# A change to a kernel

A Trainium2 kernel in raw Bass. Each change is traced through the code before it is run; then its result is given, and at the end why.

## The reference

~~~python
import numpy as np
import jax
import jax.numpy as jnp
def _softmax(x, axis=-1):
    return jax.nn.softmax(x, axis=axis)
def _gelu(x):
    return jax.nn.gelu(x, approximate=True)
def _silu(x):
    return jax.nn.silu(x)
def _sigmoid(x):
    return jax.nn.sigmoid(x)
def _layernorm(x, axis=-1, eps=1e-05):
    m = jnp.mean(x, axis=axis, keepdims=True)
    v = jnp.var(x, axis=axis, keepdims=True)
    return (x - m) / jnp.sqrt(v + eps)
def _scatter_add(tgt, idx, src, axis=0):
    return tgt.at[idx].add(src)
def _segment_sum(src, seg, n):
    return jax.ops.segment_sum(src, seg, n)
kernel_name = 'mk_adj_resnorm_d2_adj_r2_3a7ebd'
def setup_inputs(seed: int=0):
    np.random.seed(seed)
    _w = jnp.asarray
    def _rec_inputs():
        import jax
        import jax.numpy as jnp
        _gk = jax.random.key(seed)
        x = 7.22e-05 + 1 * jax.random.normal(jax.random.fold_in(_gk, 1), (16, 512, 128), jnp.float32)
        _a = jax.random.bernoulli(jax.random.fold_in(_gk, 2), 0.03125, (512, 512))
        _a = jnp.logical_or(_a, jnp.swapaxes(_a, -1, -2))
        _a = jnp.logical_or(_a, jnp.eye(512, dtype=bool))
        _af = _a.astype(jnp.float32)
        _af = _af * jax.random.uniform(jax.random.fold_in(_gk, 3), (512, 512), jnp.float32, 0.05, 0.000976562)
        adj = _af
        return (x, adj)
    x, adj = _rec_inputs()
    def _L0_gnn_setup():
        import jax, jax.numpy as jnp
        import numpy as np
        N_STEPS = 8
        SPATIAL_SCALE = 1.0
        key = jax.random.key(seed)
        ks = jax.random.split(key, 6)
        B, N, D = (32, 512, 128)
        x = jax.random.normal(ks[0], (B, N, D), dtype=jnp.float32)
        adj_mx = jax.random.uniform(ks[1], (N, N), dtype=jnp.float32) / N
        alpha_train = jnp.ones((N,), dtype=jnp.float32)
        w = jnp.eye(D, dtype=jnp.float32) + 0.01 * jax.random.normal(ks[2], (D, D), dtype=jnp.float32)
        d = jax.random.uniform(ks[3], (D,), dtype=jnp.float32)
        fc_in_w = jax.random.normal(ks[4], (D, D), dtype=jnp.float32) * (1.0 / np.sqrt(D))
        fc_in_b = jnp.zeros((D,), dtype=jnp.float32)
        return {'x': x, 'adj_mx': adj_mx, 'alpha_train': alpha_train, 'w': w, 'd': d, 'fc_in_w': fc_in_w, 'fc_in_b': fc_in_b, 'vt': 0}
    _L0_gnn_all = _L0_gnn_setup()
    _L0_gnn_in = {k: v for k, v in _L0_gnn_all.items() if k in ('alpha_train', 'w', 'd', 'fc_in_w', 'fc_in_b')}
    del _L0_gnn_all
    def _L1_gnn_setup():
        import jax, jax.numpy as jnp
        import numpy as np
        B, N, IN_DIM, OUT_DIM, H = (2, 2048, 128, 128, 4)
        HEAD_DIM = OUT_DIM // H
        EDGE_P = 0.01
        key = jax.random.key(seed)
        k1, k2, k3 = jax.random.split(key, 3)
        h = jax.random.normal(k1, (B, N, IN_DIM), dtype=jnp.float32)
        W = jax.random.normal(k2, (IN_DIM, 3 * OUT_DIM), dtype=jnp.float32) / np.sqrt(IN_DIM)
        adj = (jax.random.uniform(k3, (N, N)) < EDGE_P).astype(jnp.float32)
        adj = jnp.maximum(adj, jnp.eye(N, dtype=jnp.float32))
        return {'h': h, 'W': W, 'adj': adj}
    _L1_gnn_all = _L1_gnn_setup()
    _L1_gnn_in = {k: v for k, v in _L1_gnn_all.items() if k in ('W',)}
    del _L1_gnn_all
    return {'x': x, 'adj': adj, 'L0_gnn_alpha_train': _L0_gnn_in['alpha_train'], 'L0_gnn_w': _L0_gnn_in['w'], 'L0_gnn_d': _L0_gnn_in['d'], 'L0_gnn_fc_in_w': _L0_gnn_in['fc_in_w'], 'L0_gnn_fc_in_b': _L0_gnn_in['fc_in_b'], 'L1_gnn_W': _L1_gnn_in['W']}
def reference(x, adj, L0_gnn_alpha_train, L0_gnn_w, L0_gnn_d, L0_gnn_fc_in_w, L0_gnn_fc_in_b, L1_gnn_W):
    import jax
    import jax.numpy as jnp
    def _L0_gnn_ref(x, adj_mx, alpha_train, w, d, fc_in_w, fc_in_b, vt):
        import jax, jax.numpy as jnp
        import numpy as np
        N_STEPS = 8
        SPATIAL_SCALE = 1.0
        x0 = jax.lax.stop_gradient(x)
        h = jnp.einsum('bnd,ed->bne', x, fc_in_w) + fc_in_b
        alph = jax.nn.sigmoid(alpha_train)[:, None]
        d_clamped = jnp.clip(d, 0.0, 1.0)
        w_eff = w * d_clamped @ w.T
        dt = jnp.float32(SPATIAL_SCALE / N_STEPS)
        def euler_step(h, _):
            ax = jnp.einsum('nm,bmd->bnd', adj_mx, h)
            f = alph * 0.5 * (ax - h) + h @ w_eff - h + x0
            return (h + dt * f, None)
        h, _ = jax.lax.scan(euler_step, h, None, length=N_STEPS)
        return h
    def _L1_gnn_ref(h, W, adj):
        import jax, jax.numpy as jnp
        import numpy as np
        B, N, IN_DIM, OUT_DIM, H = (2, 2048, 128, 128, 4)
        HEAD_DIM = OUT_DIM // H
        EDGE_P = 0.01
        Bn, Nn, _ = h.shape
        qkv = h @ W
        qkv = qkv.reshape(Bn, Nn, 3, H, HEAD_DIM).transpose(2, 0, 3, 1, 4)
        q, k, v = (qkv[0], qkv[1], qkv[2])
        mask = jnp.where(adj == 0, -jnp.inf, 0.0)
        scores = jnp.einsum('bhid,bhjd->bhij', q, k) / np.sqrt(HEAD_DIM) + mask
        attn = jax.nn.softmax(scores, axis=-1)
        out = jnp.einsum('bhij,bhjd->bhid', attn, v)
        return out.transpose(0, 2, 1, 3).reshape(Bn, Nn, OUT_DIM)
    x = _layernorm(x + _L0_gnn_ref(x, adj, L0_gnn_alpha_train, L0_gnn_w, L0_gnn_d, L0_gnn_fc_in_w, L0_gnn_fc_in_b, 0), axis=-1)
    x = _layernorm(x + _L1_gnn_ref(x, L1_gnn_W, adj), axis=-1)
    return x
_drawn_inputs = setup_inputs
def setup_inputs(seed=0):
    import zlib
    import numpy as np
    out = dict(_drawn_inputs(seed))
    spreads = {'L0_gnn_alpha_train': (1.0, 0.2), 'L0_gnn_fc_in_b': (0.0, 0.1)}
    factors = {}
    for name, (base, spread) in spreads.items():
        noise = np.random.default_rng([zlib.crc32(name.encode()), seed]).standard_normal(out[name].shape)
        drawn = base * np.exp(spread * noise) if base else spread * noise
        out[name] = jnp.asarray(drawn.astype(out[name].dtype))
    for name, factor in factors.items():
        out[name] = (out[name] * factor).astype(out[name].dtype)
    return out
~~~

## The kernel

This version passes the check below. Parts that the changes do not touch are left out, as marked.

~~~python
from contextlib import ExitStack
import concourse.bass as bass
from concourse import mybir
F32 = mybir.dt.float32
F32R = mybir.dt.float32r
ALU = mybir.AluOpType
ACT = mybir.ActivationFunctionType
B, N, D = 16, 512, 128
P = 128
NT = N // P
IPG = 2
NG = B // IPG
STEPS = 8
DT = 1.0 / STEPS
H = 4
HD = D // H
SCALE = HD ** -0.5
EPS = 1e-5
NEG = -1e30
SLOT = D + 2
RS = STEPS + 1
PW = 3
# ... lines 23 to 28 stand in the diff
L0_SPLIT = (("Z", 1), ("XT", 0), ("Z", 2), ("YT", 0), ("YT", 1))
UPB = len(L0_UNITS)
# ... lines 31 to 62 stand in the diff
    for kind, n, i in LATE_EVENTS if late else EVENTS:
        if late and kind == "S" and n == 1 and not (prep and j == 0):
            continue
        if kind == "HORNER":
            for piece, m in HORNER[n] if horner else ():
                yield piece, m, 0
        elif prep and kind in PREP_KINDS or att and kind in ATT_KINDS or end and kind in END_KINDS:
            yield kind, n, i
def run_iterations(eng, iteration):
# ... lines 72 to 81 left out
    iteration(NG, 1, False, False, True, True)
    iteration(NG + 1, 0, False, False, False, True)
def carry_waits(eng, passed):
    eng.sem_inc(passed, 1)
def gnn_kernel(nc, x, adj, alpha, w, d, fc_w, fc_b, w_qkv, out):
    with ExitStack() as ctx:
        def sb(name, shape, dt=F32):
            return ctx.enter_context(nc.sbuf_tensor(name, shape, dt))
        def sem(name):
# ... lines 91 to 96 stand in the diff
        Rl = sb("Rl", [P, RS, D], F32R)
        rb = sb("rb", [P, BLK, D], F32R)
        Wst = sb("Wst", [P, N], F32R)
        W_sb = sb("W_sb", [P, 3 * D])
# ... lines 101 to 112 left out
        YT = sb("YT", [P, N])
        u = sb("u", [P, NT, D])
        x1 = sb("x1", [P, NT, D])
        x1res = sb("x1res", [P, 2, NT, D])
        x1T = sb("x1T", [P, N])
        qh = sb("qh", [P, N], F32R)
# ... lines 119 to 135 stand in the diff
        rec = sb("rec", [P, H * NT])
        att = sb("att", [P, NT, D])
        y = sb("y", [P, NT, D])
        stats = sb("stats", [P, 2, NT, 6])
        mv = sb("mv", [P, 2, NT, 2])
        var = sb("var", [P, 2, NT])
# ... lines 142 to 160 stand in the diff
        in_qkv = sem("in_qkv")
        in_alpha = sem("in_alpha")
        c_ident = sem("c_ident")
        c_pool = sem("c_pool")
        dve_passed = sem("dve_passed")
        pool_passed = sem("pool_passed")
        c_pow = sem("c_pow")
        c_vec = sem("c_vec")
# ... lines 169 to 177 left out
        pt_lo = sem("pt_lo")
# ... lines 179 to 182 left out
        bias_mm = sem("bias_mm")
# ... lines 184 to 189 left out
        u_ev = sem("u_ev")
        l0_ev = [sem("l0_ev0"), sem("l0_ev1")]
        x_high = sem("x_high")
        x_split = sem("x_split")
        x1_done = sem("x1_done")
        x1_kept = sem("x1_kept")
# ... lines 196 to 207 stand in the diff
        c_ev = sem("c_ev")
        r_done = sem("r_done")
        z_done = sem("z_done")
        y_done = sem("y_done")
        y_out = sem("y_out")
        ln = [sem("ln1"), sem("ln2")]
        root = [sem("root1"), sem("root2")]
        C_FREE = 1
# ... lines 216 to 223 stand in the diff
            return UPB * it + L0_UNITS.index(piece)
        def l0_free(it, bank, count):
            return EPB[bank] * it + count
        def s_unit(a, h, i):
            return (a * H + h) * NT + i
# ... lines 229 to 232 left out
        def _(sp):
# ... lines 234 to 243 left out
            def iteration(g, j, horner, prep, attend, end):
                it = g * IPG + j
                if horner and not (is_last(g) and j == 1):
                    if not isinstance(it, int) or it > 0:
                        sp.wait_ge(l0_mm, l0_unit(it - 1, ("XT", 0)) + 1)
                        sp.wait_ge(x_split, it)
                    sp.dma_start(xin[:, 1 - j:2 - j, :, :], x_v[:, bass.ds(it + 1, 1)]).then_inc(xin_in[1 - j], 16)
                def store():
                    sp.wait_ge(y_done, it - END + 1)
                    sp.dma_start(out_v[:, bass.ds(it - END, 1)],
                                 y[:, :, :].rearrange("p (o t) d -> p o t d", o=1)).then_inc(y_out, 16)
# ... lines 255 to 276 stand in the diff
        def _(pool):
            nc.gpsimd.memset(ident[:, :], 0.0).then_inc(c_ident, 1)
            pool.wait_ge(c_ident, 1)
            nc.gpsimd.affine_select(out=ident[:, :], in_=ident[:, :], compare_op=ALU.not_equal, fill=1.0,
# ... lines 281 to 291 left out
            for i in range(PW):
                nc.gpsimd.memset(f(sel[:, i, :]).rearrange("p (h r) -> p h r", r=QUAD)[:, 0:3, i:RS:PW],
                                 1.0).then_inc(c_pool, 1)
            for t in range(NT):
                pool.wait_ge(p_hi, t + 1)
                nc.gpsimd.tensor_tensor(Pl[:, t, :], P_sb[:, t, :], f(Ph[:, t, :]),
                                        ALU.subtract).then_inc(p_lo, 1)
            def low_x(b, parity):
# ... lines 300 to 323 stand in the diff
            act.wait_ge(in_alpha, 16)
            nc.scalar.activation(rate[:, :], alph[:, :], ACT.Tanh, scale=0.5).then_inc(c_act, 1)
            for t in range(NT):
                act.wait_ge(p_sb, t + 1)
                nc.scalar.activation(Ph[:, t, :], P_sb[:, t, :], ACT.Copy).then_inc(p_hi, 1)
            def power_high(i, m):
                act.wait_ge(pt_mm, i * NT + m + 1)
                nc.scalar.activation(PTh[:, i, m, :], P_BANKS[m][:, :], ACT.Copy).then_inc(pt_hi, 1)
            for i in range(PW - 1):
# ... lines 333 to 340 left out
            act.wait_ge(bias_mm, 1)
            nc.scalar.activation(Wst[0:3 * QUAD, :], psM[0:3 * QUAD, :], ACT.Copy).then_inc(bias_hi, 1)
            for c in range(3):
                q0, q1 = 4 * c, min(4 * c + 4, RS)
                act.wait_ge(rt_mm, c + 1)
                nc.scalar.activation(Rh[:, q0:q1, :], R_BANKS[c][:, 0:(q1 - q0) * D].rearrange(
                    "p (q d) -> p q d", d=D), ACT.Copy).then_inc(rt_hi, 1)
            act.wait_ge(bias_mm, 2)
            nc.scalar.activation(rb[0:3 * QUAD, :, :], psM[0:3 * QUAD, 0:BLK * D].rearrange(
# ... lines 350 to 363 stand in the diff
                for kind, n, i in events(j, horner, prep, attend, end):
                    if kind == "XS":
                        if not (is_last(g) and j == 1):
                            split_x(1 - j, g + j + 1)
                    elif (kind, n) in L0_SPLIT:
                        act.wait_ge(l0_mm, l0_unit(it, (kind, n)) + 1)
                        bank = psL[L0_BANK[L0_UNITS.index((kind, n))]]
                        if kind == "YT":
                            high(bank[:, :].rearrange("p (t d) -> p t d", d=D), Yh[:, :, :]).then_inc(l0_hi, 1)
                        else:
                            high(bank[:, :], zh[:, n, :]).then_inc(l0_hi, 1)
                    elif (kind, n) in L0_UNITS:
                        act.wait_ge(l0_mm, l0_unit(it, (kind, n)) + 1)
                        bank = L0_BANK[L0_UNITS.index((kind, n))]
                        nc.scalar.activation(YT[:, :], psL[bank][:, :], ACT.Copy).then_inc(l0_ev[bank], 1)
                    elif kind == "UT":
                        act.wait_ge(ut_mm, p + 1)
                        if not isinstance(p, int) or p > 0:
                            act.wait_ge(x1_done, p)
                        nc.scalar.activation(u[:, :, :].rearrange("p t d -> p (t d)"), psL[1][:, :],
                                             ACT.Copy).then_inc(u_ev, 1)
                    elif kind == "X1T":
                        act.wait_ge(m_mm, MPB * p + 1)
                        nc.scalar.activation(x1T[:, :], psM[:, :], ACT.Copy).then_inc(m_ev, 1)
# ... lines 388 to 395 stand in the diff
                        act.wait_ge(m_mm, MPB * p + n + 1)
# ... lines 397 to 408 stand in the diff
            run_iterations(act, iteration)
        @block.tensor
        def _(pe):
            mm = nc.tensor.matmul
# ... lines 413 to 416 left out
            nc.tensor.transpose(psM[:, 0:D], w_sb[:, :], ident[:, :]).then_inc(c_pe, 1)
            pe.wait_ge(c_vec, 3)
            mm(psM[:, 0:D], wdT[:, :], wT[:, :], start=True, stop=True).then_inc(c_pe, 1)
            def recurrence(t):
                pe.wait_ge(rec_ev, t + 1)
                for c in range(t // 3 + 1):
                    k0, k1 = 3 * c, min(3 * c + 3, t + 1)
                    last = mm(R_BANKS[c][:, 0:(k1 - k0) * SLOT], Qm[:, :],
                              Rst[:, t % 2, 1 + k0:1 + k1, :], start=True, stop=True)
                last.then_inc(rec_mm, 1)
            def power(i, m):
                at = slice(m * P, (m + 1) * P)
# ... lines 429 to 440 left out
            for t in range(NT):
                pe.wait_ge(p_sb, t + 1)
                for m in range(NT):
                    last = nc.tensor.transpose(P_BANKS[m][:, t * P:(t + 1) * P],
# ... lines 445 to 458 left out
            for i in range(PW):
                for k in range(NT if i else 1):
                    for part in (PTh, PTl) if i else (spread,):
                        last = mm(psM[0:3 * QUAD, :], sel[:, i, 0:3 * QUAD],
                                  part[:, i - 1, k, :] if i else repeated(part[:, :], N // D),
                                  start=i == 0, stop=i == PW - 1 and k == NT - 1 and part is PTl)
            last.then_inc(bias_mm, 1)
            pe.wait_ge(bias_in, 2)
            for c in range(3):
                for q in range(4 * c, min(4 * c + 4, RS)):
                    last = nc.tensor.transpose(R_BANKS[c][:, (q - 4 * c) * D:(q - 4 * c + 1) * D],
                                               Rst[:, STEPS % 2, 1 + q, 0:D], ident[:, :])
                last.then_inc(rt_mm, 1)
            pe.wait_ge(bias_lo, 1)
# ... lines 473 to 478 stand in the diff
                bank = psL[1 if block != 1 else 0][:, :]
                mm(bank, rb[0:3 * QUAD, block, :], Wst[0:3 * QUAD, :], start=True, stop=False)
                for i in range(PW):
                    k = block * PW + i
                    if block == BLK - 1 and i == PW - 1:
                        pe.wait_ge(l0_ev[0], l0_free(it, 0, 2))
                    mm(bank, Rh[:, k, :], zh[:, i, :], start=False, stop=False)
                    mm(bank, Rh[:, k, :], zl[:, i, :], start=False, stop=False)
                    last = mm(bank, Rl[:, k, :], zh[:, i, :], start=False, stop=block == BLK - 1 and i == PW - 1)
                return last
            def apply_power(bank, high, low, i, fresh):
                for k in range(NT):
                    mm(bank[:, :], high[:, k, :], PTh[:, i, k, :], start=fresh and k == 0, stop=False)
# ... lines 492 to 505 stand in the diff
                for kind, n, i in events(j, horner, prep, attend, end):
                    if kind in ("X1T", "Q", "K", "V"):
                        pe.wait_ge(m_ev, MPB * p + n)
                    if kind == "XT":
                        pe.wait_ge(xin_in[j], 16 * (g + 1))
                        if not isinstance(it, int) or it > 0:
                            pe.wait_ge(u_ev, it)
                        for t in range(NT):
                            last = nc.tensor.transpose(psL[1][:, t * P:(t + 1) * P], xin[:, j, t, :], ident[:, :])
# ... lines 515 to 523 left out
                    elif kind == "C" and n == 2:
                        pe.wait_ge(l0_ev[1], l0_free(it, 1, 1))
                        if isinstance(it, int) and it == 0:
                            pe.wait_ge(bias_lo, 2)
                        coefficients(it, n).then_inc(l0_mm, 1)
                    elif kind == "C":
                        if n == 0:
                            pe.wait_ge(l0_ev[1], l0_free(it, 1, 3))
                        coefficients(it, n)
                    elif kind == "J":
                        if n == 0:
# ... lines 535 to 542 stand in the diff
                            pe.wait_ge(l0_ev[1], l0_free(p + 1, 1, 0))
                        elif n == 0:
                            pe.wait_ge(l0_ev[1], l0_free(it, 1, 2))
                        else:
                            pe.wait_ge(l0_ev[0], l0_free(it, 0, 3))
                        bank = psL[1] if kind == "UT" else psL[L0_BANK[L0_UNITS.index((kind, n))]]
                        for t in range(NT):
                            nodes = slice(t * P, (t + 1) * P)
                            last = nc.tensor.transpose(bank[:, nodes], YT[:, nodes], ident[:, :])
# ... lines 552 to 557 stand in the diff
                    elif kind in ("Q", "K"):
                        cols = slice(0, D) if kind == "Q" else slice(D, 2 * D)
                        mm(psM[:, :], W_sb[:, cols], x1T[:, :], start=True, stop=True).then_inc(m_mm, 1)
                    elif kind == "V":
                        cols = slice(2 * D, 3 * D)
                        for t in range(NT):
                            nodes = slice(t * P, (t + 1) * P)
# ... lines 565 to 595 stand in the diff
                            rows = slice(h * HD, (h + 1) * HD)
                            last = mm(psO[rows, :], V[:, j, n, rows], ET[:, h, n, :],
                                      start=n == 0, stop=n == NT - 1)
                        if n == NT - 1:
                            last.then_inc(o_mm, 1)
                    elif kind == "CB":
                        pe.wait_ge(o_ev, e + 1)
                        for t in range(NT):
                            last = nc.tensor.transpose(psO[:, t * P:(t + 1) * P],
# ... lines 605 to 608 left out
        def _(dve):
            V_ = nc.vector
# ... lines 611 to 666 left out
            for h in range(3):
                k_cols = bass.AP(x1res, bcols.offset + h * QUAD,
                                 [list(bcols.ap[0]), [3 * QUAD + PW, BLK], [1, PW]])
                ins = V_.tensor_copy(k_cols, last_r[:, 1:1 + RS, D].rearrange("p (q i) -> p q i", i=PW))
            ins.then_inc(bias_in, 1)
            V_.tensor_tensor(last_r[:, 1, 0:D], last_r[:, 1, 0:D], ident[:, :], ALU.add).then_inc(bias_in, 1)
            dve.wait_ge(bias_hi, 1)
            V_.tensor_tensor(Wst[QUAD:2 * QUAD, :], psM[QUAD:2 * QUAD, :], f(Wst[QUAD:2 * QUAD, :]),
                             ALU.subtract).then_inc(bias_lo, 1)
            dve.wait_ge(bias_hi, 2)
            V_.tensor_tensor(rb[2 * QUAD:3 * QUAD, :, :], psM[2 * QUAD:3 * QUAD, 0:BLK * D].rearrange(
# ... lines 678 to 691 stand in the diff
                s = ln[which]
                for t in range(NT):
                    ins = V_.bn_stats(stats[:, which, t, :], src(t))
                ins.then_inc(s, 1)
                dve.wait_ge(s, 3 * count + 1)
                carry_waits(dve, dve_passed)
                for t in range(NT):
                    ins = V_.bn_aggr(mv[:, which, t, :], stats[:, which, t, :])
                ins.then_inc(s, 1)
                dve.wait_ge(s, 3 * count + 2)
                V_.tensor_scalar(var[:, which, :], mv[:, which, :, 1], EPS, None, ALU.add).then_inc(s, 1)
            def normalise(which, count, src, dst):
                dve.wait_ge(root[which], count + 1)
                for t in range(NT):
# ... lines 706 to 712 stand in the diff
                if not fresh or i >= 2:
                    dve.wait_ge(s_exp, s - 1)
# ... lines 715 to 721 stand in the diff
                for kind, n, i in events(j, horner, prep, attend, end):
                    if (kind, n) in L0_SPLIT:
                        dve.wait_ge(l0_hi, HPB * it + L0_SPLIT.index((kind, n)) + 1)
                        bank = L0_BANK[L0_UNITS.index((kind, n))]
                        if kind == "YT":
                            low(psL[bank][:, :].rearrange("p (t d) -> p t d", d=D), Yh[:, :, :],
                                Yl[:, :, :]).then_inc(l0_ev[bank], 1)
                        else:
                            low(psL[bank][:, :], zh[:, n, :], zl[:, n, :]).then_inc(l0_ev[bank], 1)
                    elif kind == "LN1A":
                        dve.wait_ge(u_ev, p + 1)
                        moments(0, p, lambda t: u[:, t, :])
                    elif kind == "LN1B":
                        dve.wait_ge(x1_kept, p)
                        normalise(0, p, lambda t: u[:, t, :],
                                  lambda t: x1[:, t, :]).then_inc(x1_done, 1)
                    elif kind in ("QL", "KL"):
                        dve.wait_ge(m_hi, (MPB - 2) * p + n)
# ... lines 740 to 754 stand in the diff
                            att[:, :, :].rearrange("p t (h d) -> p t h d", h=H),
# ... lines 756 to 769 stand in the diff
    import numpy as _np
    import concourse.bacc as _bacc
    from concourse import mybir as _mybir
    from concourse.bass_utils import run_bass_kernel_spmd as _run
# ... lines 774 to 783 left out
~~~

## The check

Each version is built for the chip and then run in the instruction-level simulator with its race detector on. The run must end, and the outputs must be finite and agree with the reference within bounds. A version can fail by a data race, a semaphore race, a deadlock, NaN or inf, wrong values, a read of memory that it has not written, or a refusal by the build. The simulator fills memory that was never written with NaN and refuses most reads of bytes that still belong to an earlier tile.

## Change 1, to the kernel above

~~~diff
--- before.py
+++ after.py
@@ -23,6 +23,7 @@
 BLK = RS // PW
 QUAD = 32
 KS = 3 * HD
+KT = KS + 2
 PREP, ATT, END = 1, 2, 3
 L0_UNITS = (("Z", 1), ("XT", 0), ("Z", 2), ("C", 2), ("YT", 0), ("J", 0), ("YT", 1), ("J", 1))
 L0_BANK = (0, 1, 0, 1, 1, 0, 0, 1)
@@ -31,32 +32,35 @@
 HPB = len(L0_SPLIT)
 EPB = (L0_BANK.count(0), L0_BANK.count(1))
 EVENTS = [
-    ("HORNER", 0, 0), ("UT", 0, 0), ("S", 1, 0), ("PV", 0, 0), ("PV", 1, 0), ("PV", 2, 0), ("PV", 3, 0),
-    ("TR", 0, 0), ("LN1A", 0, 0), ("S", 1, 1), ("OT", 0, 0), ("TR", 0, 1), ("LN1B", 0, 0), ("HORNER", 1, 0),
-    ("HORNER", 2, 0), ("TR", 0, 2), ("CB", 0, 0), ("TR", 0, 3), ("X1T", 0, 0), ("S", 1, 2), ("S", 1, 3),
-    ("HORNER", 3, 0), ("S", 2, 0), ("S", 2, 1), ("Q", 1, 0), ("S", 2, 2), ("TR", 1, 0), ("S", 2, 3),
-    ("TR", 1, 1), ("QL", 1, 0), ("HORNER", 4, 0), ("LN2A", 0, 0), ("TR", 1, 2), ("HORNER", 5, 0), ("K", 2, 0),
-    ("TR", 1, 3), ("KL", 2, 0), ("TR", 2, 0), ("S", 3, 0), ("HORNER", 6, 0), ("LN2B", 0, 0), ("HORNER", 7, 0),
-    ("TR", 2, 1), ("S", 3, 1), ("HORNER", 8, 0), ("HORNER", 9, 0), ("S", 3, 2), ("TR", 2, 2), ("S", 3, 3),
-    ("TR", 2, 3), ("HORNER", 10, 0), ("TR", 3, 0), ("S0", 0, 0), ("TR", 3, 1), ("S0", 0, 1), ("TR", 3, 2),
-    ("V", 3, 0), ("S0", 0, 2), ("TR", 3, 3), ("S0", 0, 3),
+    ("HORNER", 0, 0), ("REC", 0, 0), ("UT", 0, 0), ("ST", 0, 0), ("S", 1, 0), ("ST", 0, 1), ("S", 1, 1), ("LN1A", 0, 0),
+    ("HORNER", 1, 0), ("ST", 0, 2), ("S", 1, 2), ("ST", 0, 3), ("S", 1, 3), ("LN1B", 0, 0),
+    ("HORNER", 2, 0), ("ST", 1, 0), ("S", 2, 0), ("ST", 1, 1), ("S", 2, 1), ("X1T", 0, 0),
+    ("HORNER", 3, 0), ("ST", 1, 2), ("S", 2, 2), ("ST", 1, 3), ("Q", 1, 0), ("QL", 1, 0),
+    ("HORNER", 4, 0), ("ST", 2, 0), ("S", 2, 3), ("ST", 2, 1), ("K", 2, 0), ("KL", 2, 0),
+    ("HORNER", 5, 0), ("STK", 0, 0), ("ST", 2, 2), ("S", 3, 0), ("ST", 2, 3), ("S", 3, 1), ("STK", 1, 0),
+    ("HORNER", 6, 0), ("HORNER", 7, 0), ("ST", 3, 0), ("S", 3, 2), ("ST", 3, 1), ("S", 3, 3), ("STK", 2, 0),
+    ("HORNER", 8, 0), ("ST", 3, 2), ("ST", 3, 3), ("V", 3, 0), ("MT", 0, 0), ("STK", 3, 0),
+    ("HORNER", 9, 0), ("S0", 0, 0), ("S0", 0, 1), ("PV", 0, 0), ("PV", 1, 0), ("PV", 2, 0), ("PV", 3, 0), ("OT", 0, 0),
+    ("HORNER", 10, 0), ("S0", 0, 2), ("CB", 0, 0), ("S0", 0, 3), ("LN2A", 0, 0), ("LN2B", 0, 0),
 ]
 LATE_EVENTS = [
-    ("S", 1, 0), ("PV", 0, 0), ("S", 1, 1), ("PV", 1, 0), ("PV", 2, 0), ("PV", 3, 0), ("UT", 0, 0), ("S", 1, 2),
-    ("LN1A", 0, 0), ("TR", 0, 0), ("S", 1, 3), ("TR", 0, 1), ("TR", 0, 2), ("OT", 0, 0), ("TR", 0, 3),
-    ("S", 2, 0), ("S", 2, 1), ("TR", 1, 0), ("TR", 1, 1), ("LN1B", 0, 0), ("S", 2, 2), ("X1T", 0, 0),
-    ("TR", 1, 2), ("S", 2, 3), ("TR", 1, 3), ("Q", 1, 0), ("QL", 1, 0), ("S", 3, 0), ("CB", 0, 0), ("K", 2, 0),
-    ("S", 3, 1), ("TR", 2, 0), ("KL", 2, 0), ("S", 3, 2), ("TR", 2, 1), ("TR", 2, 2), ("S", 3, 3),
-    ("LN2A", 0, 0), ("TR", 2, 3), ("S0", 0, 0), ("S0", 0, 1), ("TR", 3, 0), ("TR", 3, 1), ("S0", 0, 2),
-    ("V", 3, 0), ("TR", 3, 2), ("S0", 0, 3), ("S0", 1, 0), ("LN2B", 0, 0), ("S0", 1, 1), ("TR", 3, 3),
-    ("S0", 1, 2), ("S0", 1, 3),
+    ("REC", 0, 0), ("UT", 0, 0), ("ST", 0, 0), ("S", 1, 0), ("ST", 0, 1), ("S", 1, 1), ("LN1A", 0, 0),
+    ("ST", 0, 2), ("S", 1, 2), ("ST", 0, 3), ("S", 1, 3), ("LN1B", 0, 0),
+    ("ST", 1, 0), ("S", 2, 0), ("ST", 1, 1), ("S", 2, 1), ("X1T", 0, 0),
+    ("ST", 1, 2), ("S", 2, 2), ("ST", 1, 3), ("Q", 1, 0), ("QL", 1, 0),
+    ("ST", 2, 0), ("S", 2, 3), ("ST", 2, 1), ("K", 2, 0), ("KL", 2, 0),
+    ("STK", 0, 0), ("ST", 2, 2), ("S", 3, 0), ("ST", 2, 3), ("S", 3, 1), ("STK", 1, 0),
+    ("ST", 3, 0), ("S", 3, 2), ("ST", 3, 1), ("S", 3, 3), ("STK", 2, 0), ("ST", 3, 2), ("ST", 3, 3), ("STK", 3, 0),
+    ("V", 3, 0), ("MT", 0, 0), ("PV", 0, 0), ("PV", 1, 0), ("PV", 2, 0), ("PV", 3, 0), ("OT", 0, 0),
+    ("S0", 0, 0), ("S0", 0, 1), ("S0", 0, 2), ("CB", 0, 0), ("S0", 0, 3), ("LN2A", 0, 0), ("LN2B", 0, 0),
+    ("S0", 1, 0), ("S0", 1, 1), ("S0", 1, 2), ("S0", 1, 3),
 ]
 HORNER = [
     [("Z", 1)], [("XT", 0)], [("Z", 2)], [("C", 2)], [("C", 1)], [("YT", 0)], [("XS", 0)], [("J", 0)], [("C", 0)], [("YT", 1)], [("J", 1)],
 ]
-PREP_KINDS = ("UT", "LN1A", "LN1B", "X1T", "Q", "QL", "K", "KL", "V", "S0")
-ATT_KINDS = ("TR", "S")
-END_KINDS = ("PV", "OT", "CB", "LN2A", "LN2B")
+PREP_KINDS = ("UT", "LN1A", "LN1B", "X1T", "Q", "QL", "K", "KL", "V", "STK", "S0")
+ATT_KINDS = ("S", "MT")
+END_KINDS = ("REC", "ST", "PV", "OT", "CB", "LN2A", "LN2B")
 MPB = 4
 def events(j, horner, prep, att, end):
     late = att and not horner
@@ -91,6 +95,7 @@
             return ctx.enter_context(nc.semaphore(name))
         ident = sb("ident", [P, P])
         mask = sb("mask", [P, NT, N])
+        maskT = sb("maskT", [P, NT, N])
         PTh = sb("PTh", [P, PW, NT, N], F32R)
         PTl = sb("PTl", [P, PW, NT, N], F32R)
         Rh = sb("Rh", [P, RS, D], F32R)
@@ -119,17 +124,18 @@
         ql = sb("ql", [P, N], F32R)
         kh = sb("kh", [P, N], F32R)
         kl = sb("kl", [P, N], F32R)
-        Qs = sb("Qs", [P, H, N], F32R)
-        Ks = sb("Ks", [P, H, N], F32R)
-        sel = Ks[:, 0:PW, 0:P]
-        spread = Ks[:, PW, 0:D]
+        Qs = sb("Qs", [P, 2, H, N], F32R)
+        Ks = sb("Ks", [P, 2, H, N], F32R)
+        sel = Ks[:, 0, 0:PW, 0:P]
+        spread = Ks[:, 0, PW, 0:D]
         V = sb("V", [P, 2, NT, D])
         w_sb, wT, wdT, Qm = (x1res[:, 0, t, :] for t in range(4))
         decay_ident = x1res[:, 1, 3, :]
         bcols = bass.AP(x1res, NT * D, [list(x1res[:, 0, 0, :].ap[0]), [3 * QUAD, BLK], [1, 3 * QUAD]])
         Sm = sb("Sm", [P, 2, N])
-        negmax = sb("negmax", [P, H * NT])
-        E = sb("E", [P, 2, NT, N])
+        negmax = sb("negmax", [P, 2, H * NT])
+        Mh = sb("Mh", [H * NT, P], F32R)
+        Ml = sb("Ml", [H * NT, P], F32R)
         ET = sb("ET", [P, H, NT, N])
         oT = sb("oT", [P, N])
         sums = sb("sums", [P, 2, H * NT])
@@ -142,19 +148,19 @@
         rstd = sb("rstd", [P, 2, NT])
         minus_half = sb("minus_half", [P, NT])
         Rst = bass.AP(ET, 0, [list(ET[:, 0, 0, :].ap[0]), [(RS + 1) * SLOT, 2], [SLOT, RS + 1], [1, SLOT]])
-        P_sb = E[:, 0, :, :]
-        adj_sb = E[:, 1, :, :]
-        Ph = Qs[:, :, :]
+        P_sb = ET[:, 2, :, :]
+        adj_sb = ET[:, 3, :, :]
+        Ph = Qs[:, 0, :, :]
         Pl = bass.AP(z, 0, [list(z[:, 0, 0, :].ap[0]), [N, NT], [1, N]])
         def bank(name):
             return ctx.enter_context(nc.psum_tensor(name, [P, N], F32))
         psL = [bank("psL0"), bank("psL1")]
         psS = [bank("psS0"), bank("psS1")]
-        psE = [bank("psE0"), bank("psE1")]
+        psT = [bank("psT0"), bank("psT1")]
         psO = bank("psO")
         psM = bank("psM")
         R_BANKS = [psL[0], psL[1], psO]
-        P_BANKS = psS + psE
+        P_BANKS = psS + psT
         in_w = sem("in_w")
         in_adj = [sem(f"in_adj{t}") for t in range(NT)]
         in_fc = sem("in_fc")
@@ -196,12 +202,19 @@
         m_mm = sem("m_mm")
         m_hi = sem("m_hi")
         m_ev = sem("m_ev")
-        stacked = [sem(f"stacked{h}") for h in range(H)]
+        stacked = [[sem(f"stacked{par}_{h}") for h in range(H)] for par in range(2)]
         s_mm = sem("s_mm")
         s_max = sem("s_max")
         s_exp = sem("s_exp")
-        t_mm = sem("t_mm")
-        t_ev = [sem("t_ev0"), sem("t_ev1")]
+        mt_mm = sem("mt_mm")
+        mt_hi = sem("mt_hi")
+        mt_lo = sem("mt_lo")
+        mt_in = sem("mt_in")
+        a_mm = sem("a_mm")
+        ones_in = sem("ones_in")
+        st_mm = sem("st_mm")
+        st_add = sem("st_add")
+        st_exp = sem("st_exp")
         o_mm = sem("o_mm")
         o_ev = sem("o_ev")
         c_mm = sem("c_mm")
@@ -216,8 +229,6 @@
         Y_FREE = 16
         def f(ap):
             return ap.bitcast(F32)
-        def e_bank(horner, i):
-            return psE[i % 2] if horner else (psE + psL)[i]
         def is_last(g):
             return isinstance(g, int) and g == NG - 1
         def l0_unit(it, piece):
@@ -255,22 +266,23 @@
                 def stack(dst, parts, h):
                     rows = slice(h * HD, (h + 1) * HD)
                     for r, part in enumerate(parts):
-                        sp.dma_start(f(dst[r * HD:(r + 1) * HD, h, :]),
-                                     f(part[rows, :])).then_inc(stacked[h], 16)
-                if end and (horner or not prep):
-                    store()
-                if prep:
-                    for h in range(H):
-                        if attend:
-                            sp.wait_ge(s_mm, s_unit(it - ATT, h, NT))
-                        if h == 0:
-                            sp.wait_ge(m_ev, MPB * (it - PREP) + 2)
-                        stack(Qs, (qh, ql, qh), h)
-                        if h == 0:
-                            sp.wait_ge(m_ev, MPB * (it - PREP) + 3)
-                        stack(Ks, (kh, kh, kl), h)
-                        if not horner and h == 1:
-                            store()
+                        sp.dma_start(f(dst[r * HD:(r + 1) * HD, 1 - j, h, :]),
+                                     f(part[rows, :])).then_inc(stacked[1 - j][h], 16)
+                a, p, e = it - ATT, it - PREP, it - END
+                for kind, n, i in events(j, horner, prep, attend, end):
+                    if kind == "MT":
+                        sp.wait_ge(mt_lo, a + 1)
+                        for row, part in enumerate((Mh, Ml)):
+                            sp.dma_start(f(Qs[KS + row:KS + row + 1, j, :, :]), f(part[:, :])).then_inc(mt_in, 16)
+                    elif kind == "STK":
+                        if end:
+                            sp.wait_ge(st_mm, s_unit(e, n, NT))
+                        if n == 0:
+                            sp.wait_ge(m_ev, MPB * p + 3)
+                        stack(Qs, (qh, ql, qh), n)
+                        stack(Ks, (kh, kh, kl), n)
+                    elif kind == "LN2B":
+                        store()
             run_iterations(sp, iteration)
             sp.wait_ge(y_out, 16 * B + Y_FREE)
         @block.gpsimd
@@ -300,24 +312,39 @@
                 pool.wait_ge(x_high, b + 1)
                 nc.gpsimd.tensor_tensor(Xl[:, :, :], xin[:, parity], f(Xh[:, :, :]), ALU.subtract).then_inc(x_split, 1)
             low_x(0, 0)
+            pool.wait_ge(bias_mm, 1)
+            pool.wait_ge(x_split, 1)
+            nc.gpsimd.memset(f(Ks[KS:KT, :, :, :]), 1.0).then_inc(ones_in, 1)
+            pool.wait_ge(ones_in, 1)
             def inverse_root(which, count):
                 pool.wait_ge(ln[which], 3 * count + 3)
                 nc.gpsimd.tensor_tensor(rstd[:, which, :], var[:, which, :], minus_half[:, :],
                                         ALU.pow).then_inc(root[which], 1)
             def iteration(g, j, horner, prep, attend, end):
                 it = g * IPG + j
-                if prep:
-                    inverse_root(0, it - PREP)
-                if end:
-                    inverse_root(1, it - END)
-                if prep:
-                    pool.wait_ge(x1_done, it - PREP + 1)
-                    if end:
-                        pool.wait_ge(z_done, it - END + 1)
-                    carry_waits(pool, pool_passed)
+                p, e = it - PREP, it - END
+                for kind, n, i in events(j, horner, prep, attend, end):
+                    if kind == "LN1A":
+                        inverse_root(0, p)
+                    elif kind == "LN2A":
+                        pool.wait_ge(c_ev, e + 1 + C_FREE)
+                        nc.gpsimd.tensor_tensor(att[:, :, :], att[:, :, :], x1res[:, j, :, :], ALU.add).then_inc(z_done, 1)
+                        if prep:
+                            pool.wait_ge(x1_done, p + 1)
+                            pool.wait_ge(z_done, e + 1)
+                            nc.gpsimd.tensor_copy(x1res[:, j, :, :], x1[:, :, :]).then_inc(x1_kept, 1)
+                        inverse_root(1, e)
+                        pool.wait_ge(root[1], e + 1)
+                        pool.wait_ge(y_out, 16 * e + Y_FREE)
+                        for t in range(NT):
+                            ins = nc.gpsimd.tensor_scalar(y[:, t, :], att[:, t, :], mv[:, 1, t, 0:1],
+                                                          rstd[:, 1, t:t + 1], ALU.subtract, ALU.mult)
+                        ins.then_inc(y_done, 1)
+                    elif kind == "XS" and not (is_last(g) and j == 1):
+                        low_x(it + 1, 1 - j)
+                if prep and not end:
+                    pool.wait_ge(x1_done, p + 1)
                     nc.gpsimd.tensor_copy(x1res[:, j, :, :], x1[:, :, :]).then_inc(x1_kept, 1)
-                if horner and not (is_last(g) and j == 1):
-                    low_x(it + 1, 1 - j)
             run_iterations(pool, iteration)
         @block.scalar
         def _(act):
@@ -350,14 +377,12 @@
                 "p (q d) -> p q d", d=D), ACT.Copy).then_inc(bias_hi, 1)
             def high(bank_ap, dst):
                 return nc.scalar.activation(dst, bank_ap, ACT.Copy)
-            def exponential(a, parity, h, i, fresh):
-                s = s_unit(a, h, i)
-                act.wait_ge(s_max, s + 1)
-                if not fresh:
-                    act.wait_ge(t_mm, s_unit(a, h - 1, 0))
-                nc.scalar.activation(E[:, h % 2, i, :], Sm[:, i % 2, :], ACT.Exp, scale=-1.0,
-                                     bias=negmax[:, h * NT + i:h * NT + i + 1],
-                                     accum_out=sums[:, parity, h * NT + i:h * NT + i + 1]).then_inc(s_exp, 1)
+            def exponential(a, parity, h, i):
+                act.wait_ge(s_max, s_unit(a, h, i) + 1)
+                at = h * NT + i
+                nc.scalar.activation(Sm[:, i % 2, :], Sm[:, i % 2, :], ACT.Exp, scale=-1.0,
+                                     bias=negmax[:, parity, at:at + 1],
+                                     accum_out=sums[:, parity, at:at + 1]).then_inc(s_exp, 1)
             def iteration(g, j, horner, prep, attend, end):
                 it = g * IPG + j
                 a, p, e = it - ATT, it - PREP, it - END
@@ -388,8 +413,9 @@
                     elif kind in ("Q", "K"):
                         act.wait_ge(m_mm, MPB * p + n + 1)
                         if kind == "Q":
-                            for h in range(H):
-                                act.wait_ge(stacked[h], 6 * 16 * p)
+                            if attend:
+                                for h in range(H):
+                                    act.wait_ge(stacked[j][h], 6 * 16 * g)
                         dst = {"Q": qh, "K": kh}[kind]
                         high(psM[:, :], dst[:, :]).then_inc(m_hi, 1)
                     elif kind == "V":
@@ -397,12 +423,17 @@
                         nc.scalar.activation(V[:, j, :, :], psM[:, :].rearrange("p (t d) -> p t d", d=D),
                                              ACT.Copy).then_inc(m_ev, 1)
                     elif kind == "S":
-                        exponential(a, 1 - j, n, i, False)
+                        exponential(a, 1 - j, n, i)
                     elif kind == "S0":
-                        exponential(p, j, n, i, not attend)
-                    elif kind == "TR" and i % 2 == 0:
-                        act.wait_ge(t_mm, s_unit(a, n, i) + 1)
-                        nc.scalar.activation(ET[:, n, i, :], e_bank(horner, i)[:, :], ACT.Copy).then_inc(t_ev[0], 1)
+                        exponential(p, j, n, i)
+                    elif kind == "MT":
+                        act.wait_ge(mt_mm, a + 1)
+                        if not isinstance(a, int) or a > 0:
+                            act.wait_ge(mt_in, 32 * a)
+                        nc.scalar.activation(Mh[:, :], psM[0:H * NT, 0:P], ACT.Copy, scale=1 / SCALE).then_inc(mt_hi, 1)
+                    elif kind == "ST":
+                        act.wait_ge(st_add, s_unit(e, n, i) + 1)
+                        nc.scalar.activation(ET[:, n, i, :], ET[:, n, i, :], ACT.Exp, scale=SCALE).then_inc(st_exp, 1)
                     elif kind == "OT":
                         act.wait_ge(o_mm, e + 1)
                         nc.scalar.activation(oT[:, :], psO[:, :], ACT.Copy).then_inc(o_ev, 1)
@@ -473,6 +504,12 @@
             for q in range(BLK):
                 last = mm(psM[0:3 * QUAD, q * D:(q + 1) * D], bcols[:, q, :], ident[:, :], start=True, stop=True)
             last.then_inc(bias_mm, 1)
+            pe.wait_ge(pt_lo, PW * NT)
+            for m in range(NT):
+                for t in range(NT):
+                    last = nc.tensor.transpose(P_BANKS[m][:, t * P:(t + 1) * P],
+                                               adj_sb[:, t, m * P:(m + 1) * P], ident[:, :])
+                last.then_inc(a_mm, 1)
             pe.wait_ge(in_qkv, 16)
             pe.wait_ge(rt_lo, 3)
             def coefficients(it, block):
@@ -492,14 +529,25 @@
                     mm(bank[:, :], high[:, k, :], PTl[:, i, k, :], start=False, stop=False)
                     last = mm(bank[:, :], low[:, k, :], PTh[:, i, k, :], start=False, stop=k == NT - 1)
                 return last
-            def scores(a, h, i, fresh):
+            def scores(a, par, pairs, h, i, fresh):
                 s = s_unit(a, h, i)
                 if i == 0:
-                    pe.wait_ge(stacked[h], 6 * 16 * (a + 1))
+                    pe.wait_ge(stacked[par][h], 6 * 16 * pairs)
+                    if fresh:
+                        pe.wait_ge(c_vec, 5 + NT)
+                        pe.wait_ge(ones_in, 1)
                 if not fresh or i >= 2:
                     pe.wait_ge(s_max, s - 1)
-                mm(psS[i % 2][:, :], Qs[0:KS, h, i * P:(i + 1) * P], Ks[0:KS, h, :],
+                mm(psS[i % 2][:, :], Qs[0:KS, par, h, i * P:(i + 1) * P], Ks[0:KS, par, h, :],
                    start=True, stop=True).then_inc(s_mm, 1)
+            def transposed_scores(e, par, h, t):
+                s = s_unit(e, h, t)
+                if h == 0 and t == 0:
+                    pe.wait_ge(mt_in, 32 * (e + 1))
+                if t >= 2 or not isinstance(s, int) or s >= 2:
+                    pe.wait_ge(st_add, s - 1)
+                mm(psT[t % 2][:, :], Ks[0:KT, par, h, t * P:(t + 1) * P], Qs[0:KT, par, h, :],
+                   start=True, stop=True).then_inc(st_mm, 1)
             def iteration(g, j, horner, prep, attend, end):
                 it = g * IPG + j
                 a, p, e = it - ATT, it - PREP, it - END
@@ -535,8 +583,6 @@
                             pe.wait_ge(l0_ev[1], l0_free(it, 1, 3))
                         else:
                             pe.wait_ge(l0_ev[0], l0_free(it, 0, 4))
-                        if isinstance(it, int) and it == 0:
-                            pe.wait_ge(pt_lo, PW * NT)
                         apply_power(psL[n], Yh, Yl, PW - 1, False).then_inc(l0_mm, 1)
                     elif kind in ("YT", "UT"):
                         if kind == "UT":
@@ -552,6 +598,8 @@
                         last.then_inc(ut_mm if kind == "UT" else l0_mm, 1)
                     elif kind == "X1T":
                         pe.wait_ge(x1_done, p + 1)
+                        if end:
+                            pe.wait_ge(mt_lo, e + 1)
                         for t in range(NT):
                             last = nc.tensor.transpose(psM[:, t * P:(t + 1) * P], x1[:, t, :], ident[:, :])
                         last.then_inc(m_mm, 1)
@@ -565,31 +613,18 @@
                             last = mm(psM[:, nodes], x1T[:, nodes], W_sb[:, cols], start=True, stop=True)
                         last.then_inc(m_mm, 1)
                     elif kind == "S":
-                        scores(a, n, i, False)
+                        scores(a, j, g, n, i, False)
                     elif kind == "S0":
-                        scores(p, n, i, not attend)
-                    elif kind == "TR":
-                        r = s_unit(a, n, i)
-                        if i == 0:
-                            pe.wait_ge(s_exp, s_unit(a, n, NT))
-                        evacuated = (a * H + n) * (NT // 2) + i // 2
-                        if not horner and not (g == NG and j == 0 and n == 0):
-                            pe.wait_ge(t_ev[i % 2], evacuated - 1)
-                        elif not horner and i >= 2:
-                            if i == 2:
-                                pe.wait_ge(l0_ev[0], EPB[0] * B)
-                            else:
-                                pe.wait_ge(u_ev, B)
-                        elif not isinstance(evacuated, int) or evacuated > 0:
-                            pe.wait_ge(t_ev[i % 2], evacuated)
-                        for t in range(NT):
-                            last = nc.tensor.transpose(e_bank(horner, i)[:, t * P:(t + 1) * P],
-                                                       E[:, n % 2, t, i * P:(i + 1) * P], ident[:, :])
-                        last.then_inc(t_mm, 1)
+                        scores(p, 1 - j, g + j, n, i, not attend)
+                    elif kind == "MT":
+                        pe.wait_ge(m_ev, MPB * (p + 1) if prep else MPB * B)
+                        pe.wait_ge(s_max, s_unit(a, H, 0))
+                        nc.tensor.transpose(psM[0:H * NT, 0:P], negmax[:, 1 - j, :], ident[:, :]).then_inc(mt_mm, 1)
+                    elif kind == "ST":
+                        transposed_scores(e, 1 - j, n, i)
                     elif kind == "PV":
                         if n == 0:
-                            for part_ev in t_ev:
-                                pe.wait_ge(part_ev, H * NT // 2 * (e + 1))
+                            pe.wait_ge(st_exp, s_unit(e, H, 0))
                             pe.wait_ge(c_ev, e + C_FREE)
                             pe.wait_ge(m_ev, MPB * (e + 1))
                         for h in range(H):
@@ -678,14 +713,17 @@
                 "p (q d) -> p q d", d=D), f(rb[2 * QUAD:3 * QUAD, :, :]), ALU.subtract).then_inc(bias_lo, 1)
             dve.wait_ge(c_pool, 9)
             V_.tensor_scalar(mask[:, :, :], adj_sb, 0.0, NEG, ALU.is_equal, ALU.mult).then_inc(c_vec, 1)
-            dve.wait_ge(c_vec, 5)
+            for m in range(NT):
+                dve.wait_ge(a_mm, m + 1)
+                V_.tensor_scalar(maskT[:, m, :], P_BANKS[m][:, :], 0.0, NEG, ALU.is_equal, ALU.mult).then_inc(c_vec, 1)
+            dve.wait_ge(c_vec, 5 + NT)
             for c in range(3):
                 q0, q1 = 4 * c, min(4 * c + 4, RS)
                 dve.wait_ge(rt_hi, c + 1)
                 V_.tensor_tensor(Rl[:, q0:q1, :], R_BANKS[c][:, 0:(q1 - q0) * D].rearrange("p (q d) -> p q d", d=D),
                                  f(Rh[:, q0:q1, :]), ALU.subtract).then_inc(rt_lo, 1)
             V_.memset(y[:, :, :], 0.0).then_inc(y_out, Y_FREE)
-            V_.memset(negmax[:, :], 0.0).then_inc(c_ev, C_FREE)
+            V_.memset(negmax[:, :, :], 0.0).then_inc(c_ev, C_FREE)
             def low(bank_ap, hi, dst):
                 return V_.tensor_tensor(dst, bank_ap, f(hi), ALU.subtract)
             def moments(which, count, src):
@@ -706,7 +744,7 @@
                     ins = V_.tensor_scalar(dst(t), src(t), mv[:, which, t, 0:1],
                                            rstd[:, which, t:t + 1], ALU.subtract, ALU.mult)
                 return ins
-            def maximum(a, h, i, fresh):
+            def maximum(a, parity, h, i, fresh):
                 s = s_unit(a, h, i)
                 at = h * NT + i
                 dve.wait_ge(s_mm, s + 1)
@@ -715,7 +753,7 @@
                 carry_waits(dve, dve_passed)
                 V_.tensor_tensor_reduce(out=Sm[:, i % 2, :], in0=psS[i % 2][:, :], in1=mask[:, i, :],
                                         scale=-SCALE, scalar=3e38, op0=ALU.add, op1=ALU.min,
-                                        accum_out=negmax[:, at:at + 1]).then_inc(s_max, 1)
+                                        accum_out=negmax[:, parity, at:at + 1]).then_inc(s_max, 1)
             def iteration(g, j, horner, prep, attend, end):
                 it = g * IPG + j
                 a, p, e = it - ATT, it - PREP, it - END
@@ -740,15 +778,25 @@
                         h_, l_ = {"QL": (qh, ql), "KL": (kh, kl)}[kind]
                         low(psM[:, :], h_[:, :], l_[:, :]).then_inc(m_ev, 1)
                     elif kind == "S":
-                        maximum(a, n, i, False)
+                        maximum(a, 1 - j, n, i, False)
                     elif kind == "S0":
-                        maximum(p, n, i, not attend)
-                    elif kind == "TR" and i % 2 == 1:
-                        dve.wait_ge(t_mm, s_unit(a, n, i) + 1)
-                        V_.tensor_copy(ET[:, n, i, :], e_bank(horner, i)[:, :]).then_inc(t_ev[1], 1)
+                        maximum(p, j, n, i, not attend)
+                    elif kind == "MT":
+                        dve.wait_ge(mt_hi, a + 1)
+                        V_.scalar_tensor_tensor(out=Ml[:, :], in0=psM[0:H * NT, 0:P], scalar=1 / SCALE,
+                                                in1=f(Mh[:, :]), op0=ALU.mult, op1=ALU.subtract).then_inc(mt_lo, 1)
+                    elif kind == "ST":
+                        if n == 0 and i == 0 and (not isinstance(e, int) or e > 0):
+                            dve.wait_ge(o_mm, e)
+                        dve.wait_ge(st_mm, s_unit(e, n, i) + 1)
+                        V_.tensor_tensor(ET[:, n, i, :], psT[i % 2][:, :], maskT[:, i, :], ALU.add).then_inc(st_add, 1)
+                    elif kind == "REC":
+                        dve.wait_ge(s_exp, s_unit(e, H, 0))
+                        V_.reciprocal(rec[:, :], sums[:, j, :]).then_inc(r_done, 1)
                     elif kind == "CB":
-                        V_.reciprocal(rec[:, :], sums[:, j, :]).then_inc(r_done, 1)
                         dve.wait_ge(c_mm, e + 1)
+                        if not isinstance(e, int) or e > 0:
+                            dve.wait_ge(y_done, e)
                         dve.wait_ge(r_done, 6 + e + 1)
                         r_b = bass.AP(rec, 0, [list(rec[:, :].ap[0]), [1, NT], [NT, H], [0, HD]])
                         V_.tensor_tensor(
@@ -756,14 +804,8 @@
                             psO[:, :].rearrange("p (t h d) -> p t h d", h=H, d=HD),
                             r_b, ALU.mult).then_inc(c_ev, 1)
                     elif kind == "LN2A":
-                        dve.wait_ge(x1_kept, e + 1)
-                        dve.wait_ge(c_ev, e + 1 + C_FREE)
-                        V_.tensor_tensor(att[:, :, :], att[:, :, :], x1res[:, j, :, :], ALU.add).then_inc(z_done, 1)
                         dve.wait_ge(z_done, e + 1)
                         moments(1, e, lambda t: att[:, t, :])
-                    elif kind == "LN2B":
-                        dve.wait_ge(y_out, 16 * e + Y_FREE)
-                        normalise(1, e, lambda t: att[:, t, :], lambda t: y[:, t, :]).then_inc(y_done, 1)
             run_iterations(dve, iteration)
 _INS = ["x", "adj", "L0_gnn_alpha_train", "L0_gnn_w", "L0_gnn_d", "L0_gnn_fc_in_w", "L0_gnn_fc_in_b", "L1_gnn_W"]
 def kernel(**inputs):
~~~

### Trace

1. Hunks in order.
   - `KT = KS + 2` (98) is added. The event tables are rewritten: `TR` goes, `REC`, `ST`, `STK`, `MT` come, and `PV`, `OT`, `CB` move late.
   - Buffers: `maskT` is new, `Qs`/`Ks`/`negmax` gain a parity, `Mh`/`Ml` are new, `E` is gone. `P_sb`/`adj_sb` now lie in `ET[:, 2:4]`, and `psE` becomes `psT`.
   - Semaphores: `stacked[par][h]`, `mt_*`, `a_mm`, `ones_in`, `st_*`.
   - SP: MT row DMAs, STK per head, store at `LN2B`. Pool: ones memset, residual add, final normalise. ACT: in-place exp on `Sm` and `ET`, and `Mh`.
   - PE: adjacency transposes, `scores`, `transposed_scores`, `MT`. DVE: `maskT`, `Ml`, mask add, `REC`.

2. Geometry. HD = 32 and KS = 96, so rows 96 and 97 of `Ks` hold ones and those of `Qs` hold `Mh` and `Ml`. `negmax` is -SCALE*max, and its transpose has row h*4+i. Multiplied by `1 / SCALE` it is -max. Sixteen rows of 128 flatten to [H, N] in the order `[1, H, N]` takes. `maskT[:, m, :]` has key on the partition and query on the free axis, as does `psT` from `Ks` stationary and `Qs` moving. The algebra holds.

3. Setup aliases. `Rst` spans 2*10*130 = 2600 elements, below 4096 where `ET[:, 2]` starts. Does the ones memset strike `sel` while it is read? `pool.wait_ge(bias_mm, 1)` follows the last reading matmul. `a_mm` transposes overwrite `P_BANKS` after `pe.wait_ge(pt_lo, PW * NT)`. The hidden setup lines that raise `pt_lo` are left out. The first scores wait for `c_vec` 9 and `ones_in` 1.

4. Space. Printed tensors give about 182,400 bytes per partition; left-out lines 101 to 112 hold at least `xin`, `Xh`, `Xl`, `Yh`, `Yl` and the z buffers, near 24,576 by their uses. That makes about 207,000 against about 208 KiB. The exact total cannot be formed; nothing printed shows an overflow.

5. Parities of the stacks. At it=2g+j, `STK` writes parity 1-j for p=it-1. `S` reads parity j for a=it-2 with count g: for it=2 (g=1), a=0 was the first stack of parity 0, 96. `S0` at it=1 uses parity 0 and g+j = 1; at it=2 parity 1 and count 1. All match. Overwriting the occupant e=it-3 waits for `st_mm` at `s_unit(e, n, NT)`, after its last reader. `qh` is rewritten only after `stacked[j][h]` reaches 96*g.

6. `MT`. At it=2, a=0, PE waits `m_ev` 4*(1+1) = 8 and `s_max` 16, then writes `psM[0:16, 0:128]`. ACT writes `Mh`, then DVE writes `Ml` after `mt_hi`. `scalar_tensor_tensor` has one PSUM input, which is legal. The next `psM` writer, X1T at it=3, waits `mt_lo` e+1 = 1. At it=17 there is no X1T, but ST (0,0) waited `mt_in` 32*15, which came behind `mt_lo` 15. `Mh` is protected by `mt_in` 32*a.

7. `ST`. Unit s waits `st_add` s-1, two banks deep. The DVE write of `ET` for a new e waits `o_mm` e, so the earlier PV is over. ACT exponentiates after `st_add`, and PV waits `st_exp` 16*(e+1).

8. `sums` and `negmax`. `REC` reads `sums[:, j]` for e after `s_exp`. `S0` rewrites parity j only after a `s_max` that DVE raises behind `REC`. MT's read of `negmax` is over by `mt_hi`, which DVE waits for before the next round.

9. Pool. `att` is filled by CB after `y_done` e, the residual add waits `c_ev` e+2, and DVE takes moments after `z_done`. Pool then waits ln[1] 3e+3 and root[1] e+1 before writing `y`, with `y_out` 16e+16 freeing it. The dropped `x1_kept` wait concerned a buffer that Pool itself now writes and reads; Pool's waits for `x1_done` and `root[1]` cover the copy before the residual add that reads it. `x1res[:, j]` is read for e and then overwritten for p, in that order.

10. The moved `PV`: which buffers does it read that `prep` work of the same iteration writes? The unchanged lines are `mm(psO[rows, :], V[:, j, n, rows], ET[:, h, n, :]` and ACT's `nc.scalar.activation(V[:, j, :, :], psM[:, :]...`. Both use index j. V for batch b is written at it=b+1, PV for b runs at it=b+3, the same j. So at one iteration `V` writes slot j for p=it-1 while `PV` needs slot j for e=it-3. Two slots suffice only when PV comes ahead of V.

11. In the old `EVENTS`, the PV entries stand near the front and `("V", 3, 0)` near the end. In the new table: `("V", 3, 0), ("MT", 0, 0), ("STK", 3, 0), ("HORNER", 9, 0), ("S0", 0, 0), ("S0", 0, 1), ("PV", 0, 0)`. V is now first. `LATE_EVENTS` has the same order.

12. By hand at it=3 (g=1, j=1): V[:, 1] holds batch 0, written at it=1. PE issues V's matmuls for p=2; ACT copies them to V[:, 1] and raises `m_ev` to 12. PE's MT waits `m_ev` MPB*(p+1) = 12, so the copy has completed before PE passes. PV for e=0 then reads V[:, 1], batch 2's values, with batch 0's probabilities. PV's own wait, `m_ev` 4*(0+1) = 4, is already met.

13. Is that a race? The overwrite is ordered before the read by MT's wait, and the next overwrite, at it=5, comes after `o_mm`. So the access is fully ordered and merely wrong. At it=10, e=7 uses batch 9; at it=16, e=13 uses batch 15. Only e=14 and e=15 (it 17 and 18, no prep) use their own V.

14. Size: batches of `x` are independent normal draws, so V of another batch is unrelated. The attention average over a few dozen neighbours, with much weight on few keys, is a visible share of the layernorm input. Fourteen of sixteen batches are finite but wrong.

15. Deadlock: SP's order (STK 0 to 2, MT, STK 3, store) matches PE's. Pool's LN1A, XS, LN2A wait only on things that precede them elsewhere. No cycle appears.

16. Weighing: the orderings traced hold, and the build risk is only the unseen space total. The certain fault is `V[:, j]` overwritten by batch e+2 before PV reads it, deterministic on every schedule. Wrong values are the forecast.

Verdict before the run: it gives wrong values (chance of passing: 4 in 100).

### Result

The version gave wrong values.

~~~text
output 0 (16, 512, 128): relative error 3.520e-01 (under 2e-2 is asked for); farthest at (10, 377, 44): -0.44650471210479736 for 2.410198211669922
~~~

## Trying a fix

Steps 10 to 12 found it: relative error 3.520e-01 against 2e-2 is `PV` using batch e+2's `V[:, j]`. The farthest point, batch 10, lies among the affected batches 0 to 13. In both tables `PV` and `OT` go ahead of `V`, so ACT's `o_mm` wait precedes its overwrite.

~~~diff
--- before.py
+++ after.py
@@ -40,6 +40,7 @@
     ("HORNER", 5, 0), ("STK", 0, 0), ("ST", 2, 2), ("S", 3, 0), ("ST", 2, 3), ("S", 3, 1), ("STK", 1, 0),
     ("HORNER", 6, 0), ("HORNER", 7, 0), ("ST", 3, 0), ("S", 3, 2), ("ST", 3, 1), ("S", 3, 3), ("STK", 2, 0),
-    ("HORNER", 8, 0), ("ST", 3, 2), ("ST", 3, 3), ("V", 3, 0), ("MT", 0, 0), ("STK", 3, 0),
-    ("HORNER", 9, 0), ("S0", 0, 0), ("S0", 0, 1), ("PV", 0, 0), ("PV", 1, 0), ("PV", 2, 0), ("PV", 3, 0), ("OT", 0, 0),
+    ("HORNER", 8, 0), ("ST", 3, 2), ("ST", 3, 3), ("PV", 0, 0), ("PV", 1, 0), ("PV", 2, 0), ("PV", 3, 0), ("OT", 0, 0),
+    ("V", 3, 0), ("MT", 0, 0), ("STK", 3, 0),
+    ("HORNER", 9, 0), ("S0", 0, 0), ("S0", 0, 1),
     ("HORNER", 10, 0), ("S0", 0, 2), ("CB", 0, 0), ("S0", 0, 3), ("LN2A", 0, 0), ("LN2B", 0, 0),
 ]
@@ -52,5 +53,5 @@
     ("STK", 0, 0), ("ST", 2, 2), ("S", 3, 0), ("ST", 2, 3), ("S", 3, 1), ("STK", 1, 0),
     ("ST", 3, 0), ("S", 3, 2), ("ST", 3, 1), ("S", 3, 3), ("STK", 2, 0), ("ST", 3, 2), ("ST", 3, 3), ("STK", 3, 0),
-    ("V", 3, 0), ("MT", 0, 0), ("PV", 0, 0), ("PV", 1, 0), ("PV", 2, 0), ("PV", 3, 0), ("OT", 0, 0),
+    ("PV", 0, 0), ("PV", 1, 0), ("PV", 2, 0), ("PV", 3, 0), ("OT", 0, 0), ("V", 3, 0), ("MT", 0, 0),
     ("S0", 0, 0), ("S0", 0, 1), ("S0", 0, 2), ("CB", 0, 0), ("S0", 0, 3), ("LN2A", 0, 0), ("LN2B", 0, 0),
     ("S0", 1, 0), ("S0", 1, 1), ("S0", 1, 2), ("S0", 1, 3),
~~~

All `ST` units still precede `PV`, so its `st_exp` wait can be met. ACT now passes `o_mm` in `OT` before copying the new V, which keeps the old slot whole until its last read. `c_ev` was raised one iteration earlier, so no cycle appears. No buffer grows and no count changes. The remaining risk is a second numerical fault hidden under the first or a left-out line; a pass is likely. Chance of passing: 88 in 100.

The patched version passed the check.

The pass bears out steps 10 to 12 and shows no second fault; the patched version was not run on a chip. The patch cures: each `PV` reads its slot ahead of `V`, in both tables. In `EVENTS` the entries `V`, `MT`, `STK` 3, `HORNER` 9 and two `S0` no longer stand between the last `ST` and `PV`; they now follow `OT`. "`c_ev` was raised one iteration earlier" is false for e=0: the setup `memset` with `C_FREE` raised it.

## Why change 1 failed

The rule comes from the code: a slot of `V` is shared by batches e and p = e+2 in one iteration, so the last read for e must be ordered before the copy for p. Before the change the tables gave that order, with `OT`, where ACT waits for `o_mm`, between `PV` and `V`. A chip would compute the same wrong values, since the semaphores enforce the reversed order (not run).

The trace in hindsight. The trace's forecast was right, and steps 10 to 12 decided it.
Step 15 is false for the late table: "STK 0 to 2, MT, STK 3" holds in `EVENTS`, but `LATE_EVENTS` has `("STK", 3, 0)` ahead of `("V", 3, 0), ("MT", 0, 0)`. SP and PE walk the same table, so no cycle follows from it.
Steps 3 and 4 rested partly on left-out lines (`pt_lo`, the hidden buffers). The failing run reached its output comparison, which settles the doubts over space and deadlock for that version, and the patched version passed without a larger buffer.

To carry over. When a software-pipelined event table is reordered, compute for each double-buffered slot which batch is written and which is read in the same iteration, and, where the read needs the earlier batch, check that it is still ordered before the write: semaphores that order the two may enforce the wrong order.
